# A change to a kernel

A Trainium2 kernel in raw Bass. Each change is traced through the code before it is run; then its result is given, and at the end why.

## The inputs

From the reference program:

~~~python
kernel_name = 'mk_xattn_ffn_d2_seqx_r8_ec6e37'
~~~

The reference program's inputs, by name, type and shape:

~~~text
x: float32 [4, 512, 128]
ctx_1024: float32 [4, 154, 128]
mask_BxS2_if0: int32 [4, 154]
L0_xattn_Wk: float32 [128, 128]
L0_xattn_bk: float32 [128]
L0_xattn_Wv: float32 [128, 128]
L0_xattn_bv: float32 [128]
L0_xattn_Wq: float32 [128, 128]
L0_xattn_bq: float32 [128]
L0_xattn_Woff: float32 [80, 128]
L0_xattn_boff: float32 [80]
L0_xattn_Wo: float32 [128, 128]
L0_xattn_bo: float32 [128]
L0_ffn_gate_w: float32 [32, 128]
L0_ffn_w1: float32 [32, 128, 96]
L0_ffn_w3: float32 [32, 128, 96]
L0_ffn_w2: float32 [32, 96, 128]
L0_ffn_e_bias: float32 [32]
L1_xattn_Wq: float32 [16, 128, 8]
L1_xattn_bq: float32 [16, 8]
L1_xattn_Wk: float32 [16, 128, 8]
L1_xattn_bk: float32 [16, 8]
L1_xattn_Wv: float32 [16, 128, 8]
L1_xattn_bv: float32 [16, 8]
L1_xattn_gamma: float32 [128]
L1_xattn_beta: float32 [128]
L1_ffn_gate_W: float32 [8, 128]
L1_ffn_W_gate: float32 [8, 512, 128]
L1_ffn_W_up: float32 [8, 512, 128]
L1_ffn_W_down: float32 [8, 128, 512]
~~~

## The kernel

This version passes the check below. Parts that the changes do not touch are left out, as marked.

~~~python
import math
from collections import namedtuple
from contextlib import ExitStack
import concourse.bass as bass
from concourse import mybir
F32 = mybir.dt.float32
F32R = mybir.dt.float32r
BF16 = mybir.dt.bfloat16
I32 = mybir.dt.int32
U32 = mybir.dt.uint32
ALU = mybir.AluOpType
ACT = mybir.ActivationFunctionType
AX_X = mybir.AxisListType.X
P = 128
B, S, D = 4, 512, 128
M = 154
H, HD = 16, 8
NK = 5
QT = S // P
GH = 4
NG = H // GH
HK = H * NK
CW = 162
E0, I0, K0 = 32, 96, 4
E1, F1D = 8, 512
C1 = E1 * F1D // P
SINK = 20
EPS = 1e-5
EXP_FLOOR = -87.33654
NT = B * QT
TOKENS = B * S
STEPS = NG * NK
ALL_STEPS = B * STEPS
PREP_SLOTS = 17
OH_LEAD = 2
SCATTER_FIRST = 24
POST_SLOTS = {9: [9], 10: [10], 11: [11], 12: [13], 13: [14], 14: [15], 15: [16], 16: [17], 17: [19], 18: [20], 19: [21, 22],
              20: [23], 21: [24], 22: [25], 23: [26], 24: [27]}
POST_LAST = max(POST_SLOTS)
HIGH_FIRST, HIGH_PIECES, LOW_PIECES = 44, 8, 4
SLOTS_OH = 4
PT_BANK = (7, 1)
PREP_USES = ("xnT", "qT", "qhg", "off", "tab1", "tab0", "dxT")
POST_USES = ("ctxT", "y", "xnT", "lg", "rank")
T0 = K0 * TOKENS // P + E0
REGION = TOKENS + P
XS_ROWS = E0 * REGION + T0 * P
PAIRS = T0 // 2
XPAIRS, YPAIRS = 6, 3
KV_EVERY, KV_FIRST = 3, 1
KV_BANKS = (7, 5)
KV_KINDS = ("keys", "keys", "values", "tail_values")
XB0, YB0 = 12, 6
SHIFTED = (0, 1, 7, 13, 19)
SCALED = [it for it in range(1, SINK - 1) if it + 1 not in SHIFTED]
K1 = 2
CHUNKS = F1D // P
TILES = K1 * TOKENS // P + E1 - 1
PAD_ROW = K1 * TOKENS
GATHERED = [16 * K0 * B] * QT + [0] * 2
SCATTERED = [16 * K0 * NT // 2] * 2 + [0]
XBUFS, YBUFS = 6, 3
PERIOD = 3 * NG
FRONT_FIRST, BACK_LAST = -11, 25
MAX_FIRST = -4
GATHER_FIRST, ADD_FIRST = -26, -16
Q_SLOTS = {-7: 0, -5: 1, -4: 2, -2: 3}
MAX_UNITS = []
# ... lines 69 to 74 left out
MAX_BANKS = (2, 6)
N_MAX = len(MAX_UNITS)
def slots_of(r_of_batch):
    return [(b, r_of_batch - PERIOD * b) for b in range(B)]
SIDE = {}
# ... lines 80 to 82 left out
        if _q in (3, 6, 9, 12):
            SIDE["ott", _b, _q // 3 - 1] = len(SIDE)
    for _b in range(B):
        _q = _r - PERIOD * _b
        if _q == -8:
            SIDE["xn2T", _b, 0] = len(SIDE)
        if _q in Q_SLOTS:
            SIDE["q", _b, Q_SLOTS[_q]] = len(SIDE)
        if _q == 23:
            SIDE["xn3T", _b, 0] = len(SIDE)
        if _q == 25:
            SIDE["cost", _b, 0] = len(SIDE)
N_CONSTS, N_LATE = 16, 19
INDEX_STEP = 17
GAP_EXPERTS = 0
Norm = namedtuple("Norm", "st mv var log rstd")
_OUTS = [((B, S, D), "float32")]
class Steps:
    def __init__(self, eng, sem):
        self.eng, self.sem, self.n = eng, sem, 0
    def tick(self, ins):
        self.n += 1
        return ins.then_inc(self.sem, 1)
    def settle(self):
        if self.n:
            self.eng.wait_ge(self.sem, self.n)
    def link(self, ins):
        self.tick(ins)
        self.settle()
def seq_kernel(nc, a, out):
    ctx = ExitStack()
    with ctx:
        def sb(name, shape, dt=F32, where=ctx):
            return where.enter_context(nc.sbuf_tensor(name, shape, dt))
        def sem(name):
            return ctx.enter_context(nc.semaphore(name))
        PS = ctx.enter_context(nc.psum_tensor("PS", [P, 8, 512], F32))
        index = nc.dram_tensor("index", [2, HK, S], BF16).ap()
        xs = nc.dram_tensor("xs", [XS_ROWS, D], F32).ap()
        ys = nc.dram_tensor("ys", [T0 * P, D], F32).ap()
        xrows = nc.dram_tensor("xrows", [TOKENS, D], F32).ap()
        zrows = nc.dram_tensor("zrows", [PAD_ROW + TILES * P, D], F32).ap()
# ... lines 125 to 156 left out
        onesb = sb("onesb", [P, P], BF16)
        ebase = sb("ebase", [P, E0])
        cx = sb("cx", [D, B, CW])
        XR = sb("XR", [P, NT, D])
        CST = sb("CST", [P, NT, E1])
# ... lines 162 to 170 left out
        def norm(n):
            return Norm(sb("st" + n, [P, QT, 6]), sb("mv" + n, [P, QT, 2]), sb("var" + n, [P, QT]), sb("log" + n, [P, QT]),
                        sb("rstd" + n, [P, QT]))
        NA, NB, NC = norm("a"), norm("b"), norm("c")
# ... lines 175 to 245 left out
        tbelow = psb("tbelow", [P, 2, E0, E0], BF16)
# ... lines 247 to 254 left out
        asb = lambda name, shape, dt=F32: sb(name, shape, dt, a_ctx)
# ... lines 256 to 258 left out
        qhi = asb("qhi", [P, 2, S], F32R)
        qtmp = asb("qtmp", [P, 2, S])
        Ex2 = asb("Ex2", [P, S])
        ots = asb("ots", [P, S])
        nmx = asb("nmx", [P, QT, GH])
        nmh = asb("nmh", [P, QT, GH], F32R)
        rden = asb("rden", [P, QT, GH])
        att = asb("att", [P, 2, QT, D])
        xn2 = asb("xn2", [P, QT, D])
        pnT = asb("pnT", [D, S])
        xn3T = asb("xn3T", [D, S])
        xn3 = xn1
        a_ctx.close()
        top_ctx.close()
        f_ctx = ExitStack()
        fsb = lambda name, shape, dt=F32: sb(name, shape, dt, f_ctx)
        with ExitStack() as raw_ctx:
            wg1r = sb("wg1r", [D, E1 * F1D], F32, raw_ctx)
            wu1r = sb("wu1r", [D, E1 * F1D], F32, raw_ctx)
        wg1l = fsb("wg1l", [D, E1 * F1D], F32R)
        wu1l = fsb("wu1l", [D, E1 * F1D], F32R)
        wd1 = fsb("wd1", [P, E1 * F1D])
        wg1h = fsb("wg1h", [D, E1 * F1D], F32R)
        wu1h = fsb("wu1h", [D, E1 * F1D], F32R)
        sR = fsb("sR", [P, NT, E1])
        sE = fsb("sE", [P, NT, E1])
        sG = fsb("sG", [P, NT, E1])
        sQ = fsb("sQ", [P, NT, E1])
        sT = fsb("sT", [P, NT, E1])
        srow = fsb("srow", [P, 4, NT])
        scol = fsb("scol", [P, 6, E1])
        smx = fsb("smx", [E1, 1])
        onesm = fsb("onesm", [P, P])
        keepm = fsb("keepm", [P, NT, E1])
        wdesc = fsb("wdesc", [P, E1])
        rbest = fsb("rbest", [P, 2, NT])
        pick = fsb("pick", [P, K1, NT, E1])
# ... lines 296 to 341 left out
        INV_SQRT = 1.0 / math.sqrt(HD)
        def prep_use(b, use):
            return len(PREP_USES) * b + PREP_USES.index(use)
        def post_use(b, use):
            return len(POST_USES) * b + POST_USES.index(use)
        def piece(n, pieces):
            width = E0 * 2 * I0 // pieces
            return slice(n * width, (n + 1) * width)
        def steps():
            for g in range(ALL_STEPS + STEPS + POST_LAST + 1 - STEPS):
                yield g
        def parts(g):
            b, n = divmod(g, STEPS)
            preps = [(b + 1, n)] if b + 1 < B and n < PREP_SLOTS else []
            posts = [(b - d, part) for d in (2, 1) if 0 <= b - d < B for part in POST_SLOTS.get(n + STEPS * (d - 1), ())]
            return preps, posts
        @block.sync
        def _(sp):
# ... lines 360 to 379 left out
            def store_index(b):
                sp.wait_ge(s["index_ready"], b + 1)
                sp.dma_start(index[b % 2], ibf[:]).then_inc(s["index_out"], 16)
            def spread(g):
                b, n = divmod(g, STEPS)
                if n == 0:
                    sp.wait_ge(s["index_out"], 16 * (b + 1))
                if g >= SLOTS_OH:
                    sp.wait_ge(s["g_ps"], g - SLOTS_OH + 1)
                rows = index[b % 2, GH * n:GH * n + GH]
                landed = s["oh_in%d" % (g % SLOTS_OH)]
                sp.dma_start(oh[:, g % SLOTS_OH, 0:GH, :], rows.unsqueeze(0).to_broadcast([P, GH, S])).then_inc(landed, 16)
                sp.dma_start(oh[:, g % SLOTS_OH, GH, :], rows.unsqueeze(0).to_broadcast([P // GH, GH, S])).then_inc(landed, 16)
# ... lines 393 to 398 left out
            def load_tile(i):
                if i % 4 == 0:
                    _, rows4[:] = nc.values_load_multi_w_load_instructions(tabi[0:1, 0, i:i + 4], [mybir.EngineType.SP], min_val=0, max_val=XS_ROWS - P)
                sp.dma_start(x0[:, i % XB0, :], xs[bass.ds(rows4[i % 4], P)]).then_inc(s["tile_in%d" % (i % XB0 // 2)], 16)
# ... lines 403 to 410 left out
            rows4 = []
            for i in range(XB0):
                load_tile(i)
            for m in range(XPAIRS, PAIRS):
                sp.wait_ge(s["x0_ps"], m - XPAIRS + 1)
                for i in (2 * m, 2 * m + 1):
                    load_tile(i)
            def store_rows(b):
                sp.wait_ge(s["xn3_ready"], b + 1)
                if b:
                    sp.wait_ge(s["xrows_out"], 16 * b)
                sp.dma_start(xrows[b * S:(b + 1) * S].rearrange("(t p) d -> p t d", p=P), xn3[:, b % 2]).then_inc(s["xrows_out"], 16)
            for b in range(B - 1):
                store_rows(b)
            sp.wait_ge(s["ot_ps"], B * NG)
            sp.wait_ge(s["ot_ev"], B * NG)
            for e in range(E1):
                cols = slice(e * F1D, (e + 1) * F1D)
                if e == 1:
                    store_rows(B - 1)
                sp.dma_start(wg1r[:, cols], a["wg1"][:, cols]).then_inc(s["expert_in"], 16)
                sp.dma_start(wu1r[:, cols], a["wu1"][:, cols]).then_inc(s["expert_in"], 16)
                sp.dma_start(wd1[:, cols], a["wd1"][:, cols]).then_inc(s["expert_in"], 16)
            for j in range(YBUFS):
                sp.wait_ge(s["scattered%d" % j], SCATTERED[j] + 16 * len(range(j, TILES, YBUFS)))
            results = zrows[0:PAD_ROW].rearrange("(k c p) d -> p k c d", k=K1, p=P)
            for b in range(B):
                for k in range(K1):
                    sp.dma_start(zb[:, b, k], results[:, k, b * QT:(b + 1) * QT]).then_inc(s["z_in%d" % b], 16)
            for b in range(B):
                sp.wait_ge(s["x_sum"], b + 1)
                sp.dma_start(out[b:b + 1].rearrange("a (t p) d -> p (a t) d", p=P), XR[:, b * QT:(b + 1) * QT])\
                  .then_inc(s["out_in"], 16)
            sp.wait_ge(s["out_in"], 16 * B)
        @block.gpsimd
        def _(pool):
# ... lines 447 to 452 left out
            def prep(b, n):
# ... lines 454 to 459 left out
                if n == 3:
                    if b == 0:
                        pool.wait_ge(s["late_in"], 16 * N_LATE)
                        pool.tensor_copy(irowb[:], irow[:]).then_inc(s["consts_made"], 1)
                        pool.tensor_copy(upperb[:], upper[:]).then_inc(s["consts_made"], 1)
                        pool.memset(onesb[:], 1.0).then_inc(s["consts_made"], 1)
                    pool.wait_ge(s["xn0_ready"], b + 1)
                    rows = XR[:, b * QT:(b + 1) * QT]
                    pool.tensor_tensor(rows, rows, bo[:].unsqueeze(1).to_broadcast([P, QT, D]), ALU.add).then_inc(s["bias_added"], 1)
                for i, (at, ch) in enumerate(((11, 1), (13, 0))):
                    if n == at:
                        tt = T1[:, b % 2]
                        pool.wait_ge(s["tab_f"], 4 * b + 2 * i + 2)
                        c.link(pool.tensor_copy(tt[:, 0, ch], tabf[:]))
                        pool.tensor_tensor(tabr[:], tabf[:], tt[:, 0, ch], ALU.subtract).then_inc(s["tab_split"], 1)
                        pool.wait_ge(s["tab_split"], 2 * b + i + 1)
                        c.link(pool.tensor_copy(tt[:, 1, ch], tabr[:]))
                        pool.tensor_tensor(tt[:, 2, ch], tabr[:], tt[:, 1, ch], ALU.subtract).then_inc(s["tab_ready"], 1)
                        pool.wait_ge(s["tab_ready"], 2 * b + i + 1)
            def weigh_values(q):
                pool.wait_ge(s["coef_ready"], q + 1)
                pool.wait_ge(s["vv_used"], NK * (q + 1))
                w = coef[:, q % 2].rearrange("p q k s -> p q (k s)").unsqueeze(2).to_broadcast([P, QT * GH, HD, NK * 2])
                v = vv[:, q % 3].rearrange("p q c k s -> p q c (k s)")
                pool.tensor_tensor(v, v, w, ALU.mult).then_inc(s["vw_ready"], 1)
            def scatter_rows(b, t):
                pool.wait_ge(s["rows_made"], b + 1)
                for k in range(K0):
                    pool.indirect_dma_start(xs[:], bass.IndirectOffsetOnAxis(ap=row0[:, QT * b + t, k:k + 1], axis=0),
                                            xn1[:, b % 2, t, :], None).then_inc(s["scattered%d" % (b % 2)], 16)
# ... lines 490 to 508 left out
            for j in range(YB0 // 2):
                pool.wait_ge(s["tile_out%d" % j], 16 * (PAIRS // YPAIRS))
            def gather_results(b, n):
                if b:
                    pool.wait_ge(s["x2_ready"], b)
                t = n // 2
                for k in range(n % 2 * 2, n % 2 * 2 + 2):
                    pool.indirect_dma_start(yb[:, b % 2, t, k, :], None, ys[:],
                                            bass.IndirectOffsetOnAxis(ap=yrow0[:, QT * b + t, k:k + 1], axis=0))\
                        .then_inc(s["gathered%d" % t], 16)
            def add_results(b, n):
                y = yb[:, b % 2]
                if n < 2:
                    half = slice(2 * n, 2 * n + 2)
                    for t in (2 * n, 2 * n + 1):
                        pool.wait_ge(s["gathered%d" % t], 16 * K0 * (b + 1))
                    w = w0all[:, b * QT + 2 * n:b * QT + 2 * n + 2].unsqueeze(3).to_broadcast([P, 2, K0, D])
                    c.link(pool.tensor_tensor(y[:, half], y[:, half], w, ALU.mult))
                    c.link(pool.tensor_tensor(y[:, half, 0:2], y[:, half, 0:2], y[:, half, 2:4], ALU.add))
                else:
                    c.link(pool.tensor_tensor(y[:, :, 0], y[:, :, 0], y[:, :, 1], ALU.add))
                    rows = XR[:, b * QT:(b + 1) * QT]
                    pool.tensor_tensor(rows, rows, y[:, :, 0], ALU.add).then_inc(s["x2_ready"], 1)
            def add_beta(b):
                rows = XR[:, b * QT:(b + 1) * QT]
                pool.wait_ge(s["xn2_ready"], b + 1)
                pool.tensor_tensor(rows, rows, beta[:].unsqueeze(1).to_broadcast([P, QT, D]), ALU.add).then_inc(s["beta_added"], 1)
            def add_attention(b):
                rows = XR[:, b * QT:(b + 1) * QT]
                pool.wait_ge(s["att_normed"], b + 1)
                pool.tensor_tensor(att[:, b % 2], att[:, b % 2], gamma[:].unsqueeze(1).to_broadcast([P, QT, D]), ALU.mult)\
                    .then_inc(s["att_scaled"], 1)
                pool.wait_ge(s["att_scaled"], b + 1)
                pool.wait_ge(s["beta_added"], b + 1)
                pool.tensor_tensor(rows, rows, att[:, b % 2], ALU.add).then_inc(s["x3_ready"], 1)
            for n in range(2 * QT):
                gather_results(0, n)
            for r in range(PERIOD + GATHER_FIRST, PERIOD * (B - 1) + BACK_LAST + 1):
                for b in range(B):
                    q = r - PERIOD * b
                    if q == -6:
                        add_beta(b)
                    if b and 0 <= q - GATHER_FIRST < 2 * QT:
                        gather_results(b, q - GATHER_FIRST)
                    if b and 0 <= q - ADD_FIRST < 3:
                        add_results(b, q - ADD_FIRST)
                    if q == 17:
                        add_attention(b)
            for e in range(E1):
                cols = slice(e * F1D, (e + 1) * F1D)
                pool.wait_ge(s["expert_in"], 48 * E1)
                for n, (high, low, raw) in enumerate(((wg1h, wg1l, wg1r), (wu1h, wu1l, wu1r))):
                    pool.tensor_copy(high[:, cols], raw[:, cols]).then_inc(s["experts1_split"], 1)
                    pool.wait_ge(s["experts1_split"], 4 * e + 2 * n + 1)
                    pool.tensor_tensor(low[:, cols], raw[:, cols], high[:, cols].bitcast(F32), ALU.subtract)\
                        .then_inc(s["experts1_split"], 1)
            def gather(i):
                if i >= XBUFS:
                    pool.wait_ge(s["xg_ps"], i - XBUFS + 1)
                pool.indirect_dma_start(xg[:, i % XBUFS, :], None, xrows[:],
                                        bass.IndirectOffsetOnAxis(ap=tok[:, i:i + 1], axis=0)).then_inc(s["gathered%d" % (i % XBUFS)], 16)
            def scatter(i):
                pool.wait_ge(s["yo_ready"], i + 1)
                pool.indirect_dma_start(zrows[:], bass.IndirectOffsetOnAxis(ap=dst[:, i:i + 1], axis=0),
                                        yo[:, i % YBUFS, :], None).then_inc(s["scattered%d" % (i % YBUFS)], 16)
            pool.wait_ge(s["tile_table_made"], 1)
            for i in range(XBUFS):
                gather(i)
# ... lines 577 to 582 left out
        def _(act):
            logs = Steps(act, s["act_step"])
            def deviation(nrm, x, n):
                act.wait_ge(s["var" + x], n)
                logs.link(act.activation(nrm.log[:], nrm.var[:], ACT.Ln))
                act.activation(nrm.rstd[:], nrm.log[:], ACT.Exp, scale=-0.5).then_inc(s["rs" + x], 1)
            def prep(b, n):
                if n == 1:
                    deviation(NA, "0", b + 1)
                if n == 2:
                    act.wait_ge(s["prep_ps"], prep_use(b, "xnT") + 1)
                    act.wait_ge(s["tab_ready"], 2 * b)
                    act.copy(xnT[:], PS[:, 4, :]).then_inc(s["prep_read"], 1)
                if n == 4:
                    act.wait_ge(s["prep_ps"], prep_use(b, "qT") + 1)
                    act.activation(qT[:], PS[:, 4, :], ACT.Identity, bias=bcol[:, 0:1]).then_inc(s["prep_read"], 1)
# ... lines 599 to 614 left out
            def tail_one_hot(g):
                slot = g % SLOTS_OH
                tail = oh[:, slot, GH, :]
                act.wait_ge(s["oh_in%d" % slot], 32 * (g // SLOTS_OH + 1))
                logs.link(act.activation(tail, tail, ACT.Abs, bias=pcol[:, 1:2], scale=-1.0))
                act.activation(tail, tail, ACT.Relu, bias=pcol[:, 6:7], scale=-1.0).then_inc(s["oh_tail"], 1)
# ... lines 621 to 626 left out
            for g in steps():
# ... lines 628 to 651 left out
                if g >= HIGH_FIRST and (g - HIGH_FIRST) % 3 == 0 and (g - HIGH_FIRST) // 3 < HIGH_PIECES:
                    cols = piece((g - HIGH_FIRST) // 3, HIGH_PIECES)
                    act.wait_ge(s["experts0_in"], 32)
                    act.copy(w0h[:, cols], w0r[:, cols]).then_inc(s["experts0_high"], 1)
            act.wait_ge(s["filled"], 1)
            for e in range(1, E0, 2):
# ... lines 658 to 660 left out
            def high_pair(m):
                act.wait_ge(s["x0_ps"], m + 1)
                if m >= 2:
                    act.wait_ge(s["gu_ps"], m - 1)
                act.copy(x0h[:, m % 2, :], PS[:, 0, 0:2 * P]).then_inc(s["x0h_ready"], 1)
            def keys_values(b, n):
                kind = KV_KINDS[n]
                bank = PS[:, KV_BANKS[n % 2 if b else 0], :]
                if kind == "keys":
                    act.wait_ge(s["k_ps"], 2 * b + n + 1)
                    if b:
                        act.wait_ge(s["kbd_ready"], 2 * b - 1 + n)
                    for i in range(2):
                        src, bias = bank[:, i * 256:i * 256 + M], bqk1[:, 1, 2 * n + i:2 * n + i + 1]
                        act.activation(ktmps[n][:, i, :], src, ACT.Identity, bias=bias)
                        last = act.activation(khis[n][:, i, :].bitcast(F32R), src, ACT.Identity, bias=bias)
                    last.then_inc(s["k_ev"], 1)
                if kind == "values":
                    act.wait_ge(s["v_ps"], 2 * b + 1)
                    act.copy(V1[:, b], bank).then_inc(s["v_ev"], 1)
                if kind == "tail_values":
                    act.wait_ge(s["v_ps"], 2 * b + 2)
                    act.wait_ge(s["zeros_made"], 4)
                    for j in range(GH):
                        w = slice(32 * j, 32 * j + 32)
                        last = act.copy(V2d[w, b, :, w], bank[w].rearrange("p (g j c) -> p g j c", g=NG, j=GH)[:, :, j, :])
                    last.then_inc(s["v_ev"], 1)
            high_pair(0)
            for m in range(PAIRS + 3):
# ... lines 690 to 697 left out
                if 1 <= m <= PAIRS:
                    u = m - 1
                    act.wait_ge(s["hT0_ps"], u + 1)
                    if u >= 2:
                        act.wait_ge(s["y0_ps"], u - 1)
                    act.copy(hT0[:, u % 2, :], PS[0:I0, 3 + u % 2, 0:2 * P]).then_inc(s["hT0_ready"], 1)
                if m >= 3:
# ... lines 705 to 714 left out
            def query(b, g):
                u = NG * b + g
                act.wait_ge(s["side_ps"], SIDE["q", b, g] + 1)
                if u >= 2:
                    act.wait_ge(s["qf_ready"], u - 1)
                act.activation(qtmp[:, u % 2, :], PS[:, 4, :], ACT.Identity, bias=bqk1[:, 0, g:g + 1])
                act.activation(qhi[:, u % 2, :], PS[:, 4, :], ACT.Identity, bias=bqk1[:, 0, g:g + 1]).then_inc(s["side_read"], 1)
            def exponentials(b, g, part):
                u = NG * b + g
                if part == 0:
                    if u >= 1:
                        act.wait_ge(s["ot_ps"], u)
                    act.wait_ge(s["s_b"], u + 1)
                    act.activation(Ex[:, 2:4, :], PS[:, 0:2, :], ACT.Exp, scale=INV_SQRT).then_inc(s["e_b"], 1)
# ... lines 729 to 733 left out
                if part == 2:
                    act.wait_ge(s["ot_ps"], u + 1)
                    if u >= 1:
                        act.wait_ge(s["side_ps"], SIDE["ott", (u - 1) // NG, (u - 1) % NG] + 1)
# ... lines 738 to 760 left out
            for it in range(SINK):
                if it in SHIFTED:
                    act.wait_ge(s["sk_row_in"], SHIFTED.index(it) + 1)
                    act.activation(sE[:], sR[:], ACT.Exp).then_inc(s["sk_row_exp"], 1)
                if it == 0:
# ... lines 766 to 773 left out
                else:
                    act.wait_ge(s["sk_col_inv"], SCALED.index(it) + 1)
                    act.activation(scol[:, 1, :], scol[:, 4, :], ACT.Ln).then_inc(s["sk_col_ln"], 1)
            act.wait_ge(s["sk_row_in"], len(SHIFTED) + 1)
            act.activation(sE[:], sR[:], ACT.Exp).then_inc(s["sk_row_exp"], 1)
            act.preload_act_table_set("silu_and_others")
            def high_rows(i):
                act.wait_ge(s["xg_ps"], i + 1)
                if i >= 2:
                    act.wait_ge(s["upp_ps"], i - 1)
                act.copy(xgh[:, i % 2, :], PS[:, 0, 0:P]).then_inc(s["xgh_ready"], 1)
# ... lines 785 to 799 left out
        def _(dve):
            dve.wait_ge(s["consts_in"], 16 * N_CONSTS)
            dve.wait_ge(s["consts_made"], 4)
            def norm_stats(c, nrm, src, var):
                for t in range(QT):
                    last = dve.bn_stats(nrm.st[:, t, :], src[:, t, :])
                c.link(last)
                for t in range(QT):
                    last = dve.bn_aggr(nrm.mv[:, t, :], nrm.st[:, t, :])
                c.link(last)
                dve.tensor_scalar(nrm.var[:], nrm.mv[:, :, 1], EPS, None, ALU.add).then_inc(s[var], 1)
            def norm_apply(nrm, src, to, x, n):
                dve.wait_ge(s["rs" + x], n)
                for t in range(QT):
                    last = dve.tensor_scalar(to[:, t, :], src[:, t, :], nrm.mv[:, t, 0:1], nrm.rstd[:, t:t + 1], ALU.subtract, ALU.mult)
                return last
            c = Steps(dve, s["dve_step"])
            length, minus_length, rlength = len3[:, 1:2], len3[:, 2:3], len3[:, 3:4]
            def prep(b, n):
# ... lines 819 to 850 left out
                if n == 13:
# ... lines 852 to 856 left out
                    c.settle()
                    dve.tensor_tensor(dxf[:], v0[:], v1[:], ALU.subtract).then_inc(s["index_ready"], 1)
                for i, (at, use) in enumerate(((11, "tab1"), (13, "tab0"))):
                    if n == at:
# ... lines 861 to 866 left out
                        dve.wait_ge(s["tab_f"], 4 * b + 2 * i + 1)
                        dve.tensor_tensor(t4[:, :, :, 1, :], ps[:, 1], t4[:, :, :, 0, :], ALU.subtract).then_inc(s["tab_f"], 1)
                        dve.wait_ge(s["tab_f"], 4 * b + 2 * i + 2)
                        dve.sem_inc(s["prep_read"], 1)
# ... lines 871 to 884 left out
            def post(b, n):
# ... lines 886 to 892 left out
                if b == B - 1 and n in (10, 15):
                    dve.wait_ge(s["experts0_high"], HIGH_PIECES)
                    for i in range(2):
                        cols = piece((n == 15) * 2 + i, LOW_PIECES)
                        dve.tensor_tensor(w0l[:, cols], w0r[:, cols], w0h[:, cols].bitcast(F32), ALU.subtract).then_inc(s["experts0_low"], 1)
                if n == 14:
                    if b >= 2:
# ... lines 900 to 939 left out
            def products(points):
                return dve.reduce_sum(pkr[:, points].rearrange("p k s q -> p (k s q)"),
                                      pk[:, points].rearrange("p k s q c -> p (k s q) c"), AX_X)
            def weigh(q):
                d = dxg[:, (q // NG) % 2, q % NG]
                c.link(dve.tensor_tensor(sc[:], pkr[:, :, 1, :], d, ALU.mult))
                c.link(dve.tensor_tensor(sc[:], sc[:], pkr[:, :, 0, :], ALU.add))
                c.link(dve.reduce_max(sm[:, 0, :], sc[:].rearrange("p k q -> p q k"), AX_X))
                dve.tensor_tensor(sc[:], sc[:], sm[:, 0, :].unsqueeze(1).to_broadcast([P, NK, QT * GH]), ALU.subtract)\
                   .then_inc(s["sc_in"], 1)
            def weights(q):
                d = dxg[:, (q // NG) % 2, q % NG]
                dve.wait_ge(s["sc_exp"], q + 1)
                w = coef[:, q % 2].rearrange("p q k s -> p k s q")
                c.link(dve.reduce_sum(sm[:, 1, :], ee[:].rearrange("p k q -> p q k"), AX_X))
                c.link(dve.reciprocal(sm[:, 2, :], sm[:, 1, :]))
                if q >= 2:
                    dve.wait_ge(s["vw_ready"], q - 1)
                c.link(dve.tensor_tensor(w[:, :, 0, :], ee[:], sm[:, 2, :].unsqueeze(1).to_broadcast([P, NK, QT * GH]), ALU.mult))
                dve.tensor_tensor(w[:, :, 1, :], w[:, :, 0, :], d, ALU.mult).then_inc(s["coef_ready"], 1)
            def combine(q):
                b, g = divmod(q, NG)
                dve.wait_ge(s["vw_ready"], q + 1)
                if g == 0 and b:
                    dve.wait_ge(s["post_ps"], post_use(b - 1, "ctxT") + 1)
                dve.reduce_sum(ctok[:, :, g * GH * HD:(g + 1) * GH * HD],
                               vv[:, q % 3].rearrange("p (t j) c k s -> p t (j c) (k s)", t=QT), AX_X).then_inc(s["comb_done"], 1)
            for n in range(PREP_SLOTS):
                prep(0, n)
            def one_hot(g):
                slot = g % SLOTS_OH
                dve.wait_ge(s["oh_in%d" % slot], 32 * (g // SLOTS_OH + 1))
                main = oh[:, slot, 0:GH, :]
                dve.tensor_scalar(main, main, pcol[:, 0:1], None, ALU.is_equal).then_inc(s["oh_main"], 1)
# ... lines 974 to 1026 left out
            def result_rows(n):
                part = slice(n % 2 * (NT * K0 // 2), (n % 2 + 1) * (NT * K0 // 2))
                shape = [P, NT * K0 // 2, E0]
                if n // 2 == 0:
                    c.link(dve.tensor_tensor(tsel[:, part], ids[:, part].unsqueeze(2).to_broadcast(shape),
                                             irow[:, 0:E0].unsqueeze(1).to_broadcast(shape), ALU.is_equal))
                if n // 2 == 1:
                    c.link(dve.tensor_tensor(tsel[:, part], tsel[:, part], skip.unsqueeze(1).to_broadcast(shape), ALU.mult))
                if n // 2 == 2:
                    c.link(dve.reduce_sum(ids[:, part], tsel[:, part], AX_X))
                if n == 5:
                    dve.tensor_tensor(yrow0[:].rearrange("p t k -> p (t k)"), back, ids, ALU.subtract).then_inc(s["yrows_made"], 1)
            def low_pair(m):
                dve.wait_ge(s["x0h_ready"], m + 1)
                if m >= 2:
                    dve.wait_ge(s["gu_ps"], m - 1)
                dve.tensor_tensor(x0l[:, m % 2, :], PS[:, 0, 0:2 * P], x0h[:, m % 2, :].bitcast(F32), ALU.subtract).then_inc(s["x0l_ready"], 1)
            def split_keys(b, n):
                dve.wait_ge(s["k_ev"], 2 * b + n + 1)
                if b == 0 and n == 0:
                    dve.wait_ge(s["zeros_made"], 4)
                gs_ = slice(2 * n, 2 * n + 2)
                for j in range(GH):
                    w = slice(32 * j, 32 * j + 32)
                    dve.scalar_tensor_tensor(out=Kbd[w, b, gs_, j, 0:M], in0=khis[n][w], scalar=pcol[w, 4:5],
                                             in1=ktmps[n][w], op0=ALU.mult, op1=ALU.add)
                    last = dve.scalar_tensor_tensor(out=Kb2[w, b, gs_, 32 * j:32 * j + M - P], in0=khis[n][w, :, P:M],
                                                    scalar=pcol[w, 4:5], in1=ktmps[n][w, :, P:M], op0=ALU.mult, op1=ALU.add)
                last.then_inc(s["kbd_ready"], 1)
# ... lines 1056 to 1076 left out
            for t in range(QT):
# ... lines 1078 to 1081 left out
                for k in range(K0):
                    last = dve.scalar_tensor_tensor(out=XR[:, t, :], in0=yb[:, 0, t, k, :], scalar=w0all[:, t, k:k + 1],
                                                    in1=XR[:, t, :], op0=ALU.mult, op1=ALU.add)
                    if t < QT - 1 or k < K0 - 1:
                        c.link(last)
            last.then_inc(s["x2_ready"], 1)
            def maxima(b, j):
                for n, (kind, g, t) in enumerate(MAX_UNITS):
# ... lines 1090 to 1100 left out
                    if t == QT - 1:
# ... lines 1102 to 1105 left out
                        dve.scalar_tensor_tensor(out=nm[:, :, :, 25], in0=nmx[:], scalar=-1.0, in1=nmh[:].bitcast(F32),
                                                 op0=ALU.mult, op1=ALU.subtract).then_inc(s["nm_ready"], 1)
                        dve.wait_ge(s["nm_ready"], NG * b + g + 1)
            def split_query(b, g):
                u = NG * b + g
                dve.wait_ge(s["side_read"], SIDE["q", b, g] + 1)
                if b >= 2:
                    dve.wait_ge(s["s_a"], NG * (b - 2) + g + 1)
                dve.scalar_tensor_tensor(out=qf[:, b % 2, g, :], in0=qhi[:, u % 2, :].bitcast(F32), scalar=pcol[:, 3:4],
                                         in1=qtmp[:, u % 2, :], op0=ALU.mult, op1=ALU.add).then_inc(s["qf_ready"], 1)
            def outputs(b, g):
                dve.wait_ge(s["side_ps"], SIDE["ott", b, g] + 1)
                if g == 0 and b >= 2:
                    dve.wait_ge(s["x3_ready"], b - 1)
                pt = PS[:, 4, :].rearrange("p (t j c) -> p t j c", t=QT, j=GH)
                c.link(dve.reciprocal(rden[:], pt[:, :, :, HD]))
                av = att[:, b % 2, :, g * GH * HD:(g + 1) * GH * HD].rearrange("p t (j c) -> p t j c", j=GH)
                for t in range(QT):
                    last = dve.tensor_tensor(av[:, t], pt[:, t, :, 0:HD], rden[:, t, :].unsqueeze(2).to_broadcast([P, GH, HD]), ALU.mult)
                last.then_inc(s["side_read"], 1)
            for r in range(FRONT_FIRST, PERIOD * (B - 1) + BACK_LAST + 1):
# ... lines 1127 to 1136 left out
                for b in range(B):
                    q = r - PERIOD * b
                    rows = XR[:, b * QT:(b + 1) * QT]
                    if q == -11:
                        dve.wait_ge(s["x2_ready"], b + 1)
                        norm_stats(c, NA, rows, "var2")
                    if q == -9:
# ... lines 1144 to 1154 left out
                    if q == 22:
                        if b >= 2:
                            dve.wait_ge(s["xrows_out"], 16 * (b - 1))
                        norm_apply(NC, rows, xn3[:, b % 2], "3", b + 1).then_inc(s["xn3_ready"], 1)
                    if q == 25:
                        dve.wait_ge(s["side_ps"], SIDE["cost", b, 0] + 1)
                        dve.tensor_scalar(CST[:, b * QT:(b + 1) * QT, :], PS[:, 4, 0:QT * E1].rearrange("p (t e) -> p t e", t=QT),
                                          -20.0, None, ALU.mult).then_inc(s["side_read"], 1)
            dve.wait_ge(s["side_read"], len(SIDE))
            dve.memset(onesm[:], 1.0).then_inc(s["sk_ones"], 1)
            c.tick(dve.memset(scol[:, 2:4, :], 0.0))
# ... lines 1166 to 1174 left out
            for it in range(SINK):
                if it in SHIFTED:
# ... lines 1177 to 1179 left out
                    c.link(dve.reduce_max(m, sR[:], AX_X))
                    dve.tensor_tensor(sR[:], sR[:], over_experts(m), ALU.subtract).then_inc(s["sk_row_in"], 1)
                    if it:
                        c.link(dve.tensor_tensor(v, v, logsum, ALU.add))
                    dve.wait_ge(s["sk_row_in"], SHIFTED.index(it) + 1)
                    if it == 0:
                        dve.reduce_max(scol[:, 0, :], sR[:].rearrange("p t e -> p e t"), AX_X).then_inc(s["sk_part_max"], 1)
                        dve.wait_ge(s["sk_turned"], 1)
                        dve.reduce_max(smx[:], PS[0:E1, 0, 0:P], AX_X).then_inc(s["sk_col_max"], 1)
                    dve.wait_ge(s["sk_row_exp"], SHIFTED.index(it) + 1)
                c.link(dve.reduce_sum(rowsum, sE[:], AX_X))
                if it == SINK - 1:
                    dve.sem_inc(s["sk_row_sum"], 1)
                c.link(dve.reciprocal(srow[:, 3, :], rowsum))
                if it == 0:
                    dve.wait_ge(s["sk_col_spread"], 1)
                    dve.tensor_tensor(sQ[:], sR[:], over_tokens(PS[:, 0, P:P + E1]), ALU.subtract).then_inc(s["sk_col_in"], 1)
                    c.link(dve.tensor_tensor(v, v, PS[:, 0, P:P + E1], ALU.add))
                    c.link(dve.tensor_tensor(sT[:], CST[:], over_tokens(v), ALU.subtract))
# ... lines 1199 to 1208 left out
                if it in SCALED:
                    dve.wait_ge(s["sk_col_sum"], it + 1)
                    dve.reciprocal(inverse, totals).then_inc(s["sk_col_inv"], 1)
                    dve.wait_ge(s["sk_col_inv"], SCALED.index(it) + 1)
                    c.link(dve.tensor_tensor(sE[:], sE[:], over_tokens(inverse), ALU.mult))
            dve.wait_ge(s["sk_row_ln"], 1)
# ... lines 1215 to 1218 left out
            c.link(dve.tensor_scalar(keepm[:], sR[:], EXP_FLOOR, None, ALU.is_ge))
            dve.wait_ge(s["sk_row_exp"], len(SHIFTED) + 1)
            c.link(dve.tensor_tensor(sE[:], sE[:], keepm[:], ALU.mult))
            left, desc = sE, wdesc[:].unsqueeze(1).to_broadcast([P, NT, E1])
# ... lines 1223 to 1279 left out
            def low_rows(i):
                dve.wait_ge(s["xgh_ready"], i + 1)
                if i >= 2:
                    dve.wait_ge(s["upp_ps"], i - 1)
                dve.tensor_tensor(xgl[:, i % 2, :], PS[:, 0, 0:P], xgh[:, i % 2, :].bitcast(F32), ALU.subtract).then_inc(s["xgl_ready"], 1)
            low_rows(0)
            for i in range(TILES + 2):
# ... lines 1287 to 1310 left out
        def _(pe):
            pe.wait_ge(s["consts_in"], 16 * N_CONSTS)
            def prep_free(b, use):
                u = prep_use(b, use)
                if u:
                    pe.wait_ge(s["prep_read"], u)
# ... lines 1317 to 1408 left out
            def turn_samples(m):
                pe.wait_ge(s["g_ev"], m + 1)
                if m >= 2:
                    pe.wait_ge(s["vv_used"], m - 1)
                for t in range(QT):
                    last = pe.transpose(PS[:, PT_BANK[m % 2], t * P:(t + 1) * P], gs[:, m % 2, t * P:(t + 1) * P], ident[:])
                last.then_inc(s["pt_ps"], 1)
# ... lines 1416 to 1434 left out
            def turn_pair(m):
                if m >= 1:
                    pe.wait_ge(s["x0l_ready"], m)
                pe.wait_ge(s["tile_in%d" % (m % XPAIRS)], 32 * (m // XPAIRS + 1))
                for i in (2 * m, 2 * m + 1):
                    last = pe.transpose(PS[:, 0, (i % 2) * P:(i % 2 + 1) * P], x0[:, i % XB0, :], ident[:])
                last.then_inc(s["x0_ps"], 1)
            def keys_values(b, n):
                kind = KV_KINDS[n]
                bank = PS[:, KV_BANKS[n % 2 if b else 0], :]
                if kind == "keys":
                    if b == 0 and n == 1:
                        pe.wait_ge(s["k_ev"], 1)
                    if b:
                        pe.wait_ge(s["v_ev"], 2 * b - 1 + n if b > 1 else 2)
                    for i in range(2):
                        g = 2 * n + i
                        last = pe.matmul(bank[:, i * 256:i * 256 + M], wk1[:, g * P:(g + 1) * P], cx[:, b, 1:1 + M], start=True, stop=True)
                    last.then_inc(s["k_ps"], 1)
                if kind == "values":
                    pe.wait_ge(s["k_ev"], 2 * b + (1 if b else 2))
                    pe.matmul(bank, cx[:, b, 1:1 + P], wv1[:], start=True, stop=False)
                    pe.matmul(bank, vrow[:, 1:1 + P], bv1[:], start=False, stop=True).then_inc(s["v_ps"], 1)
                if kind == "tail_values":
                    if b:
                        pe.wait_ge(s["k_ev"], 2 * b + 2)
                    else:
                        pe.wait_ge(s["v_ev"], 1)
                    pe.wait_ge(s["tailsp"], b + 1)
                    pe.matmul(bank, ctailp[:, b], wv1[:], start=True, stop=False)
                    pe.matmul(bank, vtailp[:], bv1[:], start=False, stop=True).then_inc(s["v_ps"], 1)
            pe.wait_ge(s["vv_used"], ALL_STEPS)
            def keep_busy(n):
                if KV_KINDS[n] == "keys":
                    pe.wait_ge(s["k_ev"], n + 1)
                else:
                    pe.wait_ge(s["v_ev"], n - 1)
                for _ in range(2):
                    pe.matmul(PS[:, 7, :], onesb[:], tbelow[:, 0].rearrange("p a b -> p (a b)")[:, 0:S], start=True, stop=True)
            def experts_of(m):
                _, e = nc.values_load_multi_w_load_instructions(tabi[0:1, 1, 2 * m:2 * m + 4], [mybir.EngineType.PE], min_val=0, max_val=E0 - 1)
                return list(e)
            turn_pair(0)
            expert = experts_of(0)
            for m in range(PAIRS + 2):
                if m + 1 < PAIRS:
                    turn_pair(m + 1)
                if m < PAIRS:
                    pe.wait_ge(s["x0h_ready"], m + 1)
                    pe.wait_ge(s["x0l_ready"], m + 1)
                    if m >= 2:
# ... lines 1486 to 1503 left out
                    last.then_inc(s["hT0_ps"], 1)
                if m >= 2:
                    u = m - 2
                    pe.wait_ge(s["hT0_ready"], u + 1)
                    if u >= 2:
                        pe.wait_ge(s["y0_ready"], u - 1)
                    for i in range(2):
                        last = pe.matmul(PS[:, 5 + u % 2, i * P:(i + 1) * P], hT0[:, u % 2, i * P:(i + 1) * P],
                                         wd0[:, bass.ds(expert[2 * u + i] * D, D)], start=True, stop=True)
                    last.then_inc(s["y0_ps"], 1)
                if m % KV_EVERY == KV_FIRST and m // KV_EVERY < len(KV_KINDS):
                    keys_values(0, m // KV_EVERY)
                elif KV_FIRST < m < PAIRS:
                    keep_busy(min((m - KV_FIRST) // KV_EVERY, len(KV_KINDS) - 1))
            pe.wait_ge(s["x0l_ready"], PAIRS)
            pe.wait_ge(s["h0_ready"], PAIRS)
            pe.wait_ge(s["hT0_ready"], PAIRS)
            pe.wait_ge(s["y0_ready"], PAIRS)
            for b in range(1, B):
                for n in range(len(KV_KINDS)):
                    keys_values(b, n)
            def side(*use):
                if SIDE[use]:
                    pe.wait_ge(s["side_read"], SIDE[use])
            def maxima(b, j):
                for n, (kind, g, t) in enumerate(MAX_UNITS):
# ... lines 1530 to 1537 left out
                    elif u == 0:
                        pe.wait_ge(s["v_ev"], 2 * B)
                    if kind == "turn":
                        pe.wait_ge(s["nm_ready"], NG * b + g + 1)
# ... lines 1542 to 1550 left out
            def turn_output(b, g):
                side("ott", b, g)
                pe.wait_ge(s["ot_ev"], NG * b + g + 1)
                for t in range(QT):
                    last = pe.transpose(PS[:, 4, t * P:(t + 1) * P], ots[:, t * P:(t + 1) * P], ident[:])
                last.then_inc(s["side_ps"], 1)
            def scores(b, g, part):
                u = NG * b + g
                q = qf[:, b % 2, g, :]
                if part == 0:
                    pe.wait_ge(s["mx_used"], N_MAX * b + MAX_UNITS.index(("turn", g, 0)) + 1)
                    if u == 0:
                        pe.wait_ge(s["k_ev"], 2 * B)
                    if u:
                        pe.wait_ge(s["ot_ev"], u)
# ... lines 1566 to 1574 left out
                if part == 2:
# ... lines 1576 to 1578 left out
                    for h in range(GH):
                        last = pe.matmul(PS[32 * h:32 * h + 32, 5, :], V1[:, b, g * P + 32 * h:g * P + 32 * h + 32],
                                         Ex[:, h, :], start=False, stop=True, skip_group_check=True)
                    last.then_inc(s["ot_ps"], 1)
            for r in range(FRONT_FIRST, PERIOD * (B - 1) + BACK_LAST + 1):
                for b in range(B):
# ... lines 1585 to 1640 left out
                    pe.wait_ge(s["lanes_made"], n // 8 + 1)
                last = pe.matmul(PS[:, 2, 0:3 * TILES], lane_of[:, n, :], tiles_of[:, n].rearrange("p v i -> p (v i)"),
                                 start=(n == 0), stop=(n == K1 * NT - 1))
            last.then_inc(s["tile_table_ps"], 1)
            def turn_rows(i):
                pe.wait_ge(s["gathered%d" % (i % XBUFS)], GATHERED[i % XBUFS] + 16 * (i // XBUFS + 1))
                if i >= 1:
                    pe.wait_ge(s["xgl_ready"], i)
                pe.transpose(PS[:, 0, 0:P], xg[:, i % XBUFS, :], ident[:]).then_inc(s["xg_ps"], 1)
            cols = []
            pe.wait_ge(s["owners_made"], 1)
            pe.wait_ge(s["experts1_split"], 4 * E1)
            pe.wait_ge(s["expert_in"], 48 * E1)
            turn_rows(0)
            for i in range(TILES + 2):
                if i < TILES:
                    col = pe.value_load(owneri[0:1, i:i + 1], min_val=0, max_val=(E1 - 1) * F1D)
                    cols.append(col)
                if i + 1 < TILES:
                    turn_rows(i + 1)
                if i < TILES:
                    pe.wait_ge(s["xgh_ready"], i + 1)
                    pe.wait_ge(s["xgl_ready"], i + 1)
                    xh, xl = xgh[:, i % 2, :], xgl[:, i % 2, :]
                    if i >= 2:
# ... lines 1666 to 1693 left out
def _layout(x, ctx_1024, mask_BxS2_if0, **w):
    import numpy as np
    f = np.float32
    def padded(m, slots, tail=()):
        fill = np.zeros(m.shape[:-1] + (32 - slots * HD,), f)
        fill[..., :len(tail)] = tail
        return np.concatenate([m] * slots + [fill], -1).reshape(m.shape[:-2] + (H * 32,))
# ... lines 1701 to 1714 left out
    a["locrow"] = np.tile(np.arange(S, dtype=f), (HK, 1))
    a["lower"] = np.tile(np.tril(np.ones((E1, E1), f), -1).reshape(1, -1), (P, 1))
    a["onerow"] = np.ones((1, P), f)
    a["irow"] = np.tile(np.arange(P, dtype=f), (P, 1))
# ... lines 1719 to 1723 left out
    a["vtailp"] = np.tile(v[:, P + 1:P + 33], (1, GH))
# ... lines 1725 to 1731 left out
    a["bo"] = np.tile(w["L0_xattn_bo"][None], (P, 1))
# ... lines 1733 to 1744 left out
    a["gamma"] = np.tile(w["L1_xattn_gamma"][None], (P, 1))
    a["beta"] = np.tile(w["L1_xattn_beta"][None], (P, 1))
    a["gw0"] = w["L0_ffn_gate_w"].T
    a["eb0"] = np.tile(w["L0_ffn_e_bias"][None], (P, 1))
# ... lines 1749 to 1752 left out
    a["ebase"] = np.tile(REGION * np.arange(E0, dtype=f), (P, 1))
# ... lines 1754 to 1759 left out
    a["mask"] = np.tile(mask_BxS2_if0[None], (HK, 1, 1))
    a["x"] = x
    return {k: np.ascontiguousarray(m) for k, m in a.items()}
def kernel(**inputs):
    import numpy as _np
    import concourse.bacc as _bacc
    from concourse.bass_utils import run_bass_kernel_spmd as _run
    nc = _bacc.Bacc("TRN2", target_bir_lowering=False, num_devices=1)
    arrays = _layout(**{k: _np.asarray(v) for k, v in inputs.items()})
    aps = {k: nc.dram_tensor("in_" + k, m.shape, mybir.dt.from_np(m.dtype), kind="ExternalInput").ap()
           for k, m in arrays.items()}
    out = nc.dram_tensor("out_0", _OUTS[0][0], F32, kind="ExternalOutput").ap()
    seq_kernel(nc, aps, out)
    r = _run(nc, [{"in_" + k: m for k, m in arrays.items()}], core_ids=[0])
    return r.results[0]["out_0"]
~~~

## The check

Each version is built for the chip and then run in the instruction-level simulator with its race detector on. The run must end, and the outputs must be finite and agree with the reference within bounds. A version can fail by a data race, a semaphore race, a deadlock, NaN or inf, wrong values, a read of memory that it has not written, or a refusal by the build. The simulator fills memory that was never written with NaN and refuses most reads of bytes that still belong to an earlier tile.

## Change 1, to the kernel above

~~~diff
--- before.py
+++ after.py
@@ -92,6 +92,7 @@
             SIDE["xn3T", _b, 0] = len(SIDE)
         if _q == 25:
             SIDE["cost", _b, 0] = len(SIDE)
+SPLIT_SLOTS = [25 + n for n in range(10)] + [38 + n for n in range(5)]
 N_CONSTS, N_LATE = 16, 19
 INDEX_STEP = 17
 GAP_EXPERTS = 0
@@ -268,18 +269,18 @@
         pnT = asb("pnT", [D, S])
         xn3T = asb("xn3T", [D, S])
         xn3 = xn1
+        with ExitStack() as raw_ctx:
+            wg1r = sb("wg1r", [D, E1 * F1D], F32, raw_ctx)
+            wu1r = sb("wu1r", [D, E1 * F1D], F32, raw_ctx)
+        wg1l = asb("wg1l", [D, E1 * F1D], F32R)
+        wu1l = asb("wu1l", [D, E1 * F1D], F32R)
         a_ctx.close()
         top_ctx.close()
         f_ctx = ExitStack()
         fsb = lambda name, shape, dt=F32: sb(name, shape, dt, f_ctx)
-        with ExitStack() as raw_ctx:
-            wg1r = sb("wg1r", [D, E1 * F1D], F32, raw_ctx)
-            wu1r = sb("wu1r", [D, E1 * F1D], F32, raw_ctx)
-        wg1l = fsb("wg1l", [D, E1 * F1D], F32R)
-        wu1l = fsb("wu1l", [D, E1 * F1D], F32R)
-        wd1 = fsb("wd1", [P, E1 * F1D])
         wg1h = fsb("wg1h", [D, E1 * F1D], F32R)
         wu1h = fsb("wu1h", [D, E1 * F1D], F32R)
+        wd1 = fsb("wd1", [P, E1 * F1D])
         sR = fsb("sR", [P, NT, E1])
         sE = fsb("sE", [P, NT, E1])
         sG = fsb("sG", [P, NT, E1])
@@ -420,17 +421,16 @@
                 if b:
                     sp.wait_ge(s["xrows_out"], 16 * b)
                 sp.dma_start(xrows[b * S:(b + 1) * S].rearrange("(t p) d -> p t d", p=P), xn3[:, b % 2]).then_inc(s["xrows_out"], 16)
+            sp.wait_ge(s["y0_ps"], PAIRS)
+            sp.wait_ge(s["x2_ready"], 1)
+            sp.dma_start(wg1r[:], a["wg1"]).then_inc(s["expert_in"], 16)
+            sp.dma_start(wu1r[:], a["wu1"]).then_inc(s["expert_in"], 16)
             for b in range(B - 1):
                 store_rows(b)
             sp.wait_ge(s["ot_ps"], B * NG)
             sp.wait_ge(s["ot_ev"], B * NG)
-            for e in range(E1):
-                cols = slice(e * F1D, (e + 1) * F1D)
-                if e == 1:
-                    store_rows(B - 1)
-                sp.dma_start(wg1r[:, cols], a["wg1"][:, cols]).then_inc(s["expert_in"], 16)
-                sp.dma_start(wu1r[:, cols], a["wu1"][:, cols]).then_inc(s["expert_in"], 16)
-                sp.dma_start(wd1[:, cols], a["wd1"][:, cols]).then_inc(s["expert_in"], 16)
+            sp.dma_start(wd1[:], a["wd1"]).then_inc(s["expert_in"], 16)
+            store_rows(B - 1)
             for j in range(YBUFS):
                 sp.wait_ge(s["scattered%d" % j], SCATTERED[j] + 16 * len(range(j, TILES, YBUFS)))
             results = zrows[0:PAD_ROW].rearrange("(k c p) d -> p k c d", k=K1, p=P)
@@ -541,6 +541,16 @@
                 pool.wait_ge(s["att_scaled"], b + 1)
                 pool.wait_ge(s["beta_added"], b + 1)
                 pool.tensor_tensor(rows, rows, att[:, b % 2], ALU.add).then_inc(s["x3_ready"], 1)
+            def split_expert(n):
+                high, low, raw = ((wg1h, wg1l, wg1r), (wu1h, wu1l, wu1r))[n // E1]
+                cols = slice(n % E1 * F1D, (n % E1 + 1) * F1D)
+                if n == 0:
+                    pool.wait_ge(s["expert_in"], 32)
+                if n % 5 == 0:
+                    pool.wait_ge(s["ot_ps"], NG * (n // 5 + 1))
+                pool.tensor_copy(high[:, cols], raw[:, cols]).then_inc(s["experts1_split"], 1)
+                pool.wait_ge(s["experts1_split"], 2 * n + 1)
+                pool.tensor_tensor(low[:, cols], raw[:, cols], high[:, cols].bitcast(F32), ALU.subtract).then_inc(s["experts1_split"], 1)
             for n in range(2 * QT):
                 gather_results(0, n)
             for r in range(PERIOD + GATHER_FIRST, PERIOD * (B - 1) + BACK_LAST + 1):
@@ -554,14 +564,10 @@
                         add_results(b, q - ADD_FIRST)
                     if q == 17:
                         add_attention(b)
-            for e in range(E1):
-                cols = slice(e * F1D, (e + 1) * F1D)
-                pool.wait_ge(s["expert_in"], 48 * E1)
-                for n, (high, low, raw) in enumerate(((wg1h, wg1l, wg1r), (wu1h, wu1l, wu1r))):
-                    pool.tensor_copy(high[:, cols], raw[:, cols]).then_inc(s["experts1_split"], 1)
-                    pool.wait_ge(s["experts1_split"], 4 * e + 2 * n + 1)
-                    pool.tensor_tensor(low[:, cols], raw[:, cols], high[:, cols].bitcast(F32), ALU.subtract)\
-                        .then_inc(s["experts1_split"], 1)
+                if r in SPLIT_SLOTS:
+                    split_expert(SPLIT_SLOTS.index(r))
+            split_expert(2 * E1 - 1)
+            pool.wait_ge(s["xrows_out"], 16 * B)
             def gather(i):
                 if i >= XBUFS:
                     pool.wait_ge(s["xg_ps"], i - XBUFS + 1)
@@ -1464,13 +1470,6 @@
                     pe.matmul(bank, ctailp[:, b], wv1[:], start=True, stop=False)
                     pe.matmul(bank, vtailp[:], bv1[:], start=False, stop=True).then_inc(s["v_ps"], 1)
             pe.wait_ge(s["vv_used"], ALL_STEPS)
-            def keep_busy(n):
-                if KV_KINDS[n] == "keys":
-                    pe.wait_ge(s["k_ev"], n + 1)
-                else:
-                    pe.wait_ge(s["v_ev"], n - 1)
-                for _ in range(2):
-                    pe.matmul(PS[:, 7, :], onesb[:], tbelow[:, 0].rearrange("p a b -> p (a b)")[:, 0:S], start=True, stop=True)
             def experts_of(m):
                 _, e = nc.values_load_multi_w_load_instructions(tabi[0:1, 1, 2 * m:2 * m + 4], [mybir.EngineType.PE], min_val=0, max_val=E0 - 1)
                 return list(e)
@@ -1513,8 +1512,6 @@
                     last.then_inc(s["y0_ps"], 1)
                 if m % KV_EVERY == KV_FIRST and m // KV_EVERY < len(KV_KINDS):
                     keys_values(0, m // KV_EVERY)
-                elif KV_FIRST < m < PAIRS:
-                    keep_busy(min((m - KV_FIRST) // KV_EVERY, len(KV_KINDS) - 1))
             pe.wait_ge(s["x0l_ready"], PAIRS)
             pe.wait_ge(s["h0_ready"], PAIRS)
             pe.wait_ge(s["hT0_ready"], PAIRS)
@@ -1650,7 +1647,7 @@
             cols = []
             pe.wait_ge(s["owners_made"], 1)
             pe.wait_ge(s["experts1_split"], 4 * E1)
-            pe.wait_ge(s["expert_in"], 48 * E1)
+            pe.wait_ge(s["expert_in"], 48)
             turn_rows(0)
             for i in range(TILES + 2):
                 if i < TILES:
~~~

### Trace

1. The hunks, in diff order:
 - `SPLIT_SLOTS` is new: r = 25..34, then 38..42, 15 entries.
 - `wg1r`/`wu1r` and `wg1l`/`wu1l` move from the base of `f_ctx` to the top of `a_ctx`. `f_ctx` now starts with `wg1h`, `wu1h`, `wd1`.
 - SP loads `wg1r` and `wu1r` whole after `y0_ps` and `x2_ready` 1. `wd1` and `store_rows(B - 1)` come after `ot_ps` and `ot_ev`.
 - Pool gets `split_expert(n)`, touching `expert_in`, `ot_ps`, `experts1_split`. It runs inside the r loop, with n = 15 after it, then a wait on `xrows_out` 64.
 - PE loses `keep_busy` (bank 7, `onesb`, `tbelow`).
 - PE's final wait on `expert_in` becomes 48.

2. Sizes. `E1 * F1D` is 4096 elements of 4 bytes, 16384 B per partition. The raw pair takes 32 KiB. `raw_ctx` closes before the low pair is allocated, so the low pair takes the same bytes. In `f_ctx`, `wg1h` is at +0, `wu1h` at +16 KiB, `wd1` at +32 KiB..+48 KiB. Formerly raw/low were at +0..32 KiB, `wd1` at +32..48 KiB and the high pair at +48..80 KiB. So `wd1` does not move, and its load keeps the waits `ot_ps` 16 and `ot_ev` 16. The total cannot be formed, because many allocations are left out.

3. Does the early raw load overwrite layer 0 data? It sits above `xn3T`, so it may lie over dead layer 0 buffers.
 - `sp.wait_ge(s["y0_ps"], PAIRS)` puts it after every PE use of `wd0` and of the split tiles.
 - The evacuated y tiles are read by DMA stores. `x2_ready` 1 comes from DVE after its gathered rows. Those gathers are issued on Pool after `tile_out%d` reaches its full count for all three pairs, so every tile store has landed.
 - `yb` is still used for b = 1..3, but it coexists with all of `a_ctx` in the passing code. Its allocation is left out, and nothing printed places it above.

4. `expert_in` counts. The raw loads give 16 + 16 = 32 and `wd1` brings 48. Can Pool's wait for 32 at n = 0 be met by part of `wd1`'s increments? The Trainium skill warns that DMAs in flight on one semaphore can fill each other's counts.
 - `wd1` is issued after `ot_ps` 16. `outputs(3, 0)` on DVE waits `x3_ready` 2, which Pool gives at r = 29 (q = 17, b = 1), after its wait at r = 25.
 - `exponentials` part 2 for u = 15 waits for `side_ps` of "ott",3,2. `turn_output(3, 2)` first waits for `side_read` covering `outputs(3, 1)`.
 - So `ot_ps` 16 follows Pool's wait, and only the raw loads can meet 32. PE's 48 is the full sum of three DMAs.

5. `experts1_split` counts. Each call adds 2. For n = 0 the wait is 1, for n = 7 it is 15, for n = 15 it is 31; the last subtraction gives 32 = `4 * E1`. Before call n the count is at most 2n, so 2n+1 can only mean that its own copy is complete. `n // E1` picks the gate pair for 0..7 and the up pair for 8..15; `n % E1` gives all eight column blocks. `SPLIT_SLOTS.index(r)` gives 0..14 and the final call is 15, so all 16 pieces are done. The subtraction writes `low` over `raw` at the same element, after `high` was taken from it. Pool handles only SBUF here, which is legal.

6. Can Pool's new waits deadlock?
 - r = 25, n = 0: needs `ot_ps` 4. `add_attention(0)` at r = 17 has already waited for batch 0's attention. The raw loads depend on nothing from Pool's later slots.
 - r = 30, n = 5: needs 8; `add_attention(1)` at r = 29 already waited for `att_normed` 2.
 - r = 38, n = 10: needs 12. `x2_ready` 4 is given at r = 22 and `add_beta(3)` runs at r = 30. The next `x3_ready` (3) is at r = 41, and the third-norm work visible for b = 2 sits later still (q = 22, r = 46). No cycle shows.
 - n = 15: `add_attention(3)` at r = 53 has passed already.

7. What do the early high writes hit? `wg1h`/`wu1h` fill +0..32 KiB at the start of the region that `top_ctx` and `a_ctx` held. The old raw load there waited for `ot_ps` and `ot_ev` 16, so its tenants are likely dead by then. The new gates are per batch: pieces 0..4 after 4, 5..9 after 8, 10..14 after 12, 15 after 16. Five pieces are 10240 B, which fits a per-batch tenant such as `Kbd[w, b, gs_, j, 0:M]`. PE's last read of batch b comes before its last `ot_ps`; the Trainium skill states that matmuls complete in program order.

8. Does a piece spill into the next batch? If the last dim of `Kbd` is 160, a batch is 4 * 4 * 160 * 4 = 10240 B and the fit is exact. At `CW` = 162 it is 10368 B, and pieces end at 10240, 20480 and 30720, below 10368, 20736 and 31104. At 154 it is 9856 B. Piece 4 would then touch batch 1, but at r = 29 it follows `add_attention(1)`. Piece 9, at r = 34, ends at 20480, above 19712, while batch 2 may still be read. The shape of `Kbd`, and whether it lies at the base, are in left-out lines. The slice `0:M` suits a padded dim as well as an exact one. This stays a risk and not a finding.

9. Do the remaining `f_ctx` buffers, now 32 KiB lower, collide? `sR` onward start at +48 KiB. DVE first writes this group after `side_read` reaches `len(SIDE)`, which covers the PE transposes and the cost product. They must also end below `wg1l`. The `a_ctx` buffers printed below it take about 22 KiB, besides the Kbd, Kb2, V1, V2d and qf family; the exact limit is not printed.

10. The rows for the second gather. `store_rows(B - 1)` waits `xn3_ready` 4 and `xrows_out` 48, then brings 64. `pool.wait_ge(s["xrows_out"], 16 * B)` orders every `gather(i)` after all stores have landed. SP takes `wd1` before that store, and both waits before it can be met without it.

11. Removing `keep_busy` removes its `k_ev`/`v_ev` waits. `keys_values(0, 1)` waits `k_ev` 1, values wait `k_ev` 2, tail values wait `v_ev` 1, and batch 1 starts after `v_ev` 2. Bank 7 therefore stays ordered with its ACT readers. The removed products had no reader.

12. Weighing. Counts, loads and the wait graph close. The riskiest access is the write of `wg1h`/`wu1h` during attention, ordered by `pool.wait_ge(s["ot_ps"], NG * (n // 5 + 1))`. It fails as a data race only if a batch's tenant is shorter than five pieces at that base, which no printed line shows. The forecast is a pass, with that race as the main alternative.

Verdict before the run: it passes the check (chance of passing: 66 in 100).

### Result

The version passed the check. It also gave the right result on a Trainium2 chip.

## Why change 1 passed

A near version failed with a data race:

~~~text
RaceCondition: Single-core race (core 0)
READ(xrows) without proper synchronization with prior op WRITE(xrows) that updates xrows_out to 64, but this READ only waited on xrows_out >= 48. Both are SDMA packets (numbered per (queue, engine) ring, over the whole run, in the order their producers registered them): prior is packets on HWDGE queue of SP (qSPDynamicHW) engines 0,1,2,3,4,5,6,7,8,9,10,11,12,13,14,15 (#320 on engine 0); current is packet #136 on SWDGE queue 0 (qPoolDynamic) engine 12: different DMA queues, and nothing but a waited semaphore orders packets across queues. Remedy: wait the earlier DMA's semaphore before issuing t [cut]
[cut]
~~~

From that version to this one:

~~~diff
--- before.py
+++ after.py
@@ -568,4 +568,5 @@
                     split_expert(SPLIT_SLOTS.index(r))
             split_expert(2 * E1 - 1)
+            pool.wait_ge(s["xrows_out"], 16 * B)
             def gather(i):
                 if i >= XBUFS:
~~~

Change 1 moves the Pool work that used to stand before the second gather. In the kernel before it, Pool ran `pool.wait_ge(s["expert_in"], 48 * E1)` first. SP had issued `store_rows(B - 1)` at `e == 1`, ahead of that expert's loads and all later ones on its queue. The Trainium skill's DMA page says that a semaphore increment lands only after every earlier write from that SDMA engine, so the full count probably covered the last store too.

Now Pool's wait is for 32, met by loads issued before any `store_rows`, and `wd1` is loaded before `store_rows(B - 1)`. Nothing on that path covers the last store. `gather(i)` reads `xrows` from Pool's queue, and its rows may belong to batch 3.

The near version lacked only `pool.wait_ge(s["xrows_out"], 16 * B)`. Its message names the pair: the WRITE of `xrows` that brings `xrows_out` to 64, and a READ ordered only behind 48. That READ is an SWDGE packet of Pool. The added line waits for 64, the full sum of four stores.

The cure, in both message and skill page, is to wait for the writer's completion semaphore in full before a DMA reads what another wrote. The simulator and chip runs agree for this version; the near version on a chip is not run.

The trace in hindsight. The forecast was right. Step 10 decided it: 64 on `xrows_out` orders every `gather(i)` after all stores. It did not say that the removed `48 * E1` wait had probably done this before.

Step 4 reaches "So `ot_ps` 16 follows Pool's wait" by a wrong route. For u = 15 the `side_ps` wait in `exponentials` part 2 stands after `act.wait_ge(s["ot_ps"], u + 1)`, so it can only bound `ot_ev` 16. The conclusion itself holds: `scores` part 0 for u = 15 waits for `ot_ev` 15, which ACT's part 2 for u = 14 holds behind `turn_output(3, 1)`, and that waits for `outputs(3, 0)`. SP also waits for `ot_ev` 16 before `wd1`, so the count of 32 is safe either way.

Steps 7 to 9 rested on left-out shapes and addresses; the 160 in step 8 was a guess. The pass settles for the checker that the early `wg1h` writes and the lowered buffers do not collide.

To carry over. When a prefetch is moved earlier and its late wait is reduced or removed, list every other DMA on that queue which the old wait also covered, and check that each reader of their data, on that queue or another, still waits for the writer's full count or for a count that covers it.
